# A change to a kernel

A Trainium2 kernel in Tile. Each change is traced through the code before it is run; then its result is given, and at the end why.

## The inputs

From the reference program:

~~~python
kernel_name = 'mk_conv_seq_d2_conv_nhwc256_87b617'
~~~

The reference program's inputs, by name, type and shape:

~~~text
x: float32 [4, 64, 64, 256]
L0_conv_norm_g: float32 [256]
L0_conv_norm_b: float32 [256]
L0_conv_in_proj_W: float32 [256, 768]
L0_conv_fwd_xproj_W: float32 [384, 64]
L0_conv_fwd_dt_W: float32 [48, 384]
L0_conv_fwd_dt_b: float32 [384]
L0_conv_fwd_A_log: float32 [384, 8]
L0_conv_fwd_D: float32 [384]
L0_conv_bwd_xproj_W: float32 [384, 64]
L0_conv_bwd_dt_W: float32 [48, 384]
L0_conv_bwd_dt_b: float32 [384]
L0_conv_bwd_A_log: float32 [384, 8]
L0_conv_bwd_D: float32 [384]
L0_conv_dw_kernel: float32 [3, 3, 1, 384]
L0_conv_pw_W: float32 [384, 384]
L0_conv_gate: float32 [384]
L0_conv_out_W: float32 [384, 256]
L0_conv_norm2_g: float32 [256]
L0_conv_norm2_b: float32 [256]
L0_conv_fuse_W1: float32 [256, 512]
L0_conv_fuse_b1: float32 [512]
L0_conv_fuse_W2: float32 [512, 256]
L0_conv_fuse_b2: float32 [256]
L1_conv_Wf: float32 [256, 32]
L1_conv_bf: float32 [32]
L1_conv_Wg: float32 [256, 32]
L1_conv_bg: float32 [32]
L1_conv_Wh: float32 [256, 256]
L1_conv_bh: float32 [256]
L1_conv_Wo: float32 [256, 256]
L1_conv_bo: float32 [256]
L1_conv_gamma: float32 [1]
~~~

## The kernel

This version passes the check below.

~~~python
from contextlib import ExitStack
import concourse.bass as bass
import concourse.tile as tile
from concourse import mybir
from concourse.masks import make_identity
from concourse._compat import with_exitstack
F32 = mybir.dt.float32
AF = mybir.ActivationFunctionType
ALU = mybir.AluOpType
AX = mybir.AxisListType
PSUM = bass.MemoryType.PSUM
DRAM = bass.MemoryType.DRAM
P = 128
DIM = 256
INNER = 384
NST = 8
RANK = 48
KD = DIM // P
KI = INNER // P
KF = 2 * DIM // P
VBUF = 5
EBUF = 7
ROWS = 8
TOK = 512
CK = DIM // 8
EPS = 1e-5
SHARE = 1.2
RATE = 7.2
_VECS = [
    ("norm_g", KD), ("norm_b", KD), ("norm2_g", KD), ("norm2_b", KD), ("fuse_b1", KF),
    ("dt_b_f", KI), ("dt_b_b", KI), ("D_f", KI), ("D_b", KI), ("gate", KI),
    ("A_f", KI * NST), ("A_b", KI * NST), ("dw", KI * 9), ("bh", KD), ("bf", 1), ("bg", 1), ("gamma", 1),
]
_AT, _n = {}, 0
for _k, _w in _VECS:
    _AT[_k] = (_n, _n + _w)
    _n += _w
NVEC = _n
@with_exitstack
def block_then_attention_kernel(
    ctx: ExitStack,
    tc: tile.TileContext,
    x: bass.AP,
    vecs: bass.AP,
    rows: bass.AP,
    w_in: bass.AP,
    w_x: bass.AP,
    w_dt: bass.AP,
    w_pw: bass.AP,
    w_out: bass.AP,
    w1: bass.AP,
    w2: bass.AP,
    w_f: bass.AP,
    w_g: bass.AP,
    w_h: bass.AP,
    w_o: bass.AP,
    out: bass.AP,
):
    nc = tc.nc
    B, H, W, _ = x.shape
    NBLK = H // ROWS
    N = H * W
    const = ctx.enter_context(tc.tile_pool(name="const", bufs=1))
    dram = ctx.enter_context(tc.tile_pool(name="dram", bufs=1, space=DRAM))
    x1d = [dram.tile([P, 4 * DIM], F32, name=f"x1d{i}") for i in range(B * NBLK)]
    fgd = [dram.tile([P, TOK], F32, name=f"fgd{i}") for i in range(B * NBLK)]
    vod = [dram.tile([P, 4 * (DIM + 1)], F32, name=f"vod{i}") for i in range(B * NBLK)]
    ident = const.tile([P, P], F32, name="ident")
    make_identity(nc, ident)
    vec = const.tile([P, NVEC], F32, name="vec")
    nc.sync.dma_start(out=vec, in_=vecs)
    row = const.tile([P, DIM], F32, name="row")
    nc.scalar.dma_start(out=row, in_=rows[:, 0, :])
    def v(name, i=0, n=1):
        a = _AT[name][0] + i
        return vec[:, a : a + n]
    xv = x.rearrange("b (i wr t2) (wc t1) c -> b i t2 wr wc (t1 c)", t2=2, wr=ROWS // 2, t1=2)
    ov = out.rearrange("b (i wr t2) (wc t1) c -> b i t2 wr wc (t1 c)", t2=2, wr=ROWS // 2, t1=2)
    wp = ctx.enter_context(tc.tile_pool(name="w", bufs=1))
    win = wp.tile([P, KD, 2 * INNER], F32, name="win")
    nc.sync.dma_start(out=win, in_=w_in.rearrange("(k p) f -> p k f", p=P))
    wx = wp.tile([P, KI, P], F32, name="wx")
    nc.scalar.dma_start(out=wx, in_=w_x.rearrange("(k p) f -> p k f", p=P))
    wdt = wp.tile([P, INNER], F32, name="wdt")
    nc.scalar.dma_start(out=wdt, in_=w_dt)
    wpw = wp.tile([P, KI, INNER], F32, name="wpw")
    nc.sync.dma_start(out=wpw, in_=w_pw.rearrange("(k p) f -> p k f", p=P))
    wout = wp.tile([P, KI, DIM], F32, name="wout")
    nc.scalar.dma_start(out=wout, in_=w_out.rearrange("(k p) f -> p k f", p=P))
    wf1 = wp.tile([P, KD, 2 * DIM], F32, name="wf1")
    nc.sync.dma_start(out=wf1, in_=w1.rearrange("(k p) f -> p k f", p=P))
    wf2 = wp.tile([P, KF, DIM], F32, name="wf2")
    nc.scalar.dma_start(out=wf2, in_=w2.rearrange("(k p) f -> p k f", p=P))
    wfg = wp.tile([P, KD, P], F32, name="w_fg")
    for h, src in enumerate((w_f, w_g)):
        nc.scalar.dma_start(
            out=wfg[:, :, 64 * h : 64 * h + 64],
            in_=src.rearrange("(k p) f -> p k f", p=P)[:, :, 64 * h : 64 * h + 64],
        )
    one = ctx.enter_context(tc.tile_pool(name="one", bufs=1))
    two = ctx.enter_context(tc.tile_pool(name="two", bufs=2))
    three = ctx.enter_context(tc.tile_pool(name="three", bufs=3))
    st = ctx.enter_context(tc.tile_pool(name="st", bufs=4))
    vp = ctx.enter_context(tc.tile_pool(name="vp", bufs=VBUF))
    ep = ctx.enter_context(tc.tile_pool(name="ep", bufs=EBUF))
    ps = ctx.enter_context(tc.tile_pool(name="ps", bufs=3, space=PSUM))
    pss = ctx.enter_context(tc.tile_pool(name="pss", bufs=1, space=PSUM))
    pso = ctx.enter_context(tc.tile_pool(name="pso", bufs=1, space=PSUM))
    NKC = N // P
    QB = 256
    NQ = N // P
    NI = NKC // 4
    def bank():
        return ps.tile([P, TOK], F32, tag="ps", name="bank")
    def behind(ins, last):
        if last is not None:
            tc.add_manual_dep(
                ins.ins, last.ins.name,
                mybir.DependencyInfo(mybir.DependencyClass.NoSync, mybir.DependencyReason.DATA), reason="side by side",
            )
        return ins
    turn = [0]
    def aside(shape=(P, TOK)):
        i = turn[0]
        turn[0] = (i + 1) % 4
        return pss.tile(list(shape), F32, tag=f"q{i}", name=f"q{i}")
    def four():
        return [
            pss.tile([P, TOK], F32, tag=f"q{i}", name=f"q{i}") for i in ((turn[0] - 1 - r) % 4 for r in range(4))
        ]
    b_in = wp.tile([P, 2 * KI], F32, name="b_in")
    b_f1 = wp.tile([P, KF], F32, name="b_f1")
    for wt, vb, vg, bt, nf in (
        (win, "norm_b", "norm_g", b_in, 2 * KI),
        (wf1, "norm2_b", "norm2_g", b_f1, KF),
    ):
        pb = bank()
        for f in range(nf):
            for k in range(KD):
                nc.tensor.matmul(
                    pb[:, f : f + 1], lhsT=wt[:, k, f * P : (f + 1) * P], rhs=v(vb, k),
                    start=(k == 0), stop=(k == KD - 1),
                )
        if bt is b_in:
            nc.vector.tensor_copy(bt, pb[:, :nf])
        else:
            nc.vector.tensor_tensor(bt, pb[:, :nf], v("fuse_b1", 0, KF), ALU.add)
        for k in range(KD):
            nc.vector.tensor_scalar(wt[:, k, :], wt[:, k, :], v(vg, k), None, ALU.mult)
    a_sc = wp.tile([P, 2, KI * NST], F32, name="a_sc")
    for d, name in enumerate(("A_f", "A_b")):
        nc.scalar.activation(a_sc[:, d, :], v(name, 0, KI * NST), AF.Exp)
    nc.vector.tensor_scalar(a_sc, a_sc, -1.0, None, ALU.mult)
    dsum = wp.tile([P, KI], F32, name="dsum")
    nc.vector.tensor_tensor(dsum, v("D_f", 0, KI), v("D_b", 0, KI), ALU.add)
    alpha = wp.tile([P, KI], F32, name="alpha")
    nc.scalar.activation(alpha, v("gate", 0, KI), AF.Sigmoid)
    half_a = wp.tile([P, KI], F32, name="half_a")
    nc.vector.tensor_scalar(half_a, alpha, 0.5, None, ALU.mult)
    one_a = wp.tile([P, KI], F32, name="one_a")
    nc.vector.tensor_scalar(one_a, alpha, -1.0, 1.0, ALU.mult, ALU.add)
    b_fg = wp.tile([P, 1], F32, name="b_fg")
    nc.vector.tensor_copy(b_fg[:64, :], v("bf")[:64, :])
    nc.vector.tensor_copy(b_fg[64:, :], v("bg")[64:, :])
    mhalf = wp.tile([P, 4], F32, name="mhalf")
    nc.gpsimd.memset(mhalf, -0.5)
    wv = wp.tile([P, KD, DIM], F32, name="wv")
    bv = wp.tile([P, DIM], F32, name="bv")
    wh = one.tile([P, KD, DIM], F32, tag="ff", name="wh")
    nc.sync.dma_start(out=wh, in_=w_h.rearrange("(k p) f -> p k f", p=P))
    wo = one.tile([P, KD, DIM], F32, tag="zs", name="wo")
    nc.scalar.dma_start(out=wo, in_=w_o.rearrange("(k p) f -> p k f", p=P))
    whT = one.tile([P, KD, DIM], F32, tag="yz", name="whT")
    for k in range(KD):
        pw = bank()
        for j in range(KD):
            nc.tensor.transpose(pw[:, j * P : (j + 1) * P], wh[:, j, k * P : (k + 1) * P], ident)
        nc.scalar.copy(whT[:, k, :], pw[:, :DIM])
    for j in range(KD):
        pw = bank()
        for k in range(KD):
            nc.tensor.matmul(
                pw[:, :DIM], lhsT=whT[:, k, j * P : (j + 1) * P], rhs=wo[:, k, :],
                start=(k == 0), stop=(k == KD - 1),
            )
        nc.vector.tensor_scalar(wv[:, j, :], pw[:, :DIM], v("gamma"), None, ALU.mult)
    bhw = one.tile([P, KD, P], F32, tag="y", name="bhw")
    for k in range(KD):
        nc.vector.tensor_copy(bhw[:, k, :], v("bh", k).to_broadcast([P, P]))
    pb = bank()
    for k in range(KD):
        nc.tensor.matmul(
            pb[:, :DIM], lhsT=bhw[:, k, :], rhs=wo[:, k, :], start=(k == 0), stop=(k == KD - 1)
        )
    bo = one.tile([P, DIM], F32, tag="norm", name="bo")
    nc.scalar.dma_start(out=bo, in_=rows[:, 1, :])
    nc.vector.tensor_tensor(bv, pb[:, :DIM], bo, ALU.add)
    nc.vector.tensor_scalar(bv, bv, v("gamma"), None, ALU.mult)
    xp = wp.tile([P, KI, ROWS + 2, W + 2], F32, name="xp")
    nc.gpsimd.memset(xp, 0.0)
    dw = wp.tile([P, 9, P], F32, name="dw")
    wide = [ep.tile([P, 2 * TOK], F32, tag="eq", name="wide") for _ in range(2)]
    diags = [dw[:, j, :] for j in range(9)] + [t[:, a : a + P] for t in wide for a in range(0, 2 * TOK, P)]
    for j in range(9 * (KI - 1)):
        nc.vector.tensor_scalar(diags[j], ident, v("dw", j), None, ALU.mult)
    heads, steps, us, merged, gates, keys = {}, {}, {}, {}, {}, {}
    ready = {"head": -1, "halo": -1, "tail": -1}
    def layernorm(dst, src):
        stats = st.tile([P, 4, 6], F32, tag="stats", name="stats")
        mv = st.tile([P, 4, 2], F32, tag="mv", name="mv")
        for t in range(4):
            nc.vector.bn_stats(stats[:, t, :], src[:, t, :])
        for t in range(4):
            nc.vector.bn_aggr(mv[:, t, :], stats[:, t, :])
        ve = st.tile([P, 4], F32, tag="ve", name="ve")
        rstd = st.tile([P, 4], F32, tag="rstd", name="rstd")
        nc.gpsimd.tensor_scalar(ve, mv[:, :, 1], EPS, None, ALU.add)
        nc.gpsimd.tensor_tensor(rstd, ve, mhalf, ALU.pow)
        for t in range(4):
            nc.vector.tensor_scalar(
                dst[:, t, :], src[:, t, :], mv[:, t, 0:1], rstd[:, t : t + 1], ALU.subtract, ALU.mult
            )
    def to_channels(dst, src):
        for k in range(KD):
            pt = aside()
            for t in range(4):
                nc.tensor.transpose(pt[:, t * P : (t + 1) * P], src[:, t, k * P : (k + 1) * P], ident)
            nc.scalar.copy(dst[:, k, :], pt)
            yield 0.44
    def load_rows(dst, at):
        b, i = divmod(at, NBLK)
        for t2 in range(2):
            for wr in range(ROWS // 2):
                nc.sync.dma_start(
                    out=dst[wr * 32 : (wr + 1) * 32, 2 * t2 : 2 * t2 + 2, :].rearrange("p t c -> p (t c)"),
                    in_=xv[b, i, t2, wr],
                )
    def load_head(at):
        xt = one.tile([P, 4, DIM], F32, tag="norm", name="xt")
        load_rows(xt, at)
        heads[at] = xt
    def head(at):
        xt = heads.pop(at)
        layernorm(xt, xt)
        yield 5.0
        xnT = two.tile([P, KD, TOK], F32, tag="xnT", name="xnT")
        yield from to_channels(xnT, xt)
        xc = three.tile([P, KI, TOK], F32, tag="xc", name="xc")
        for f in range(KI):
            pp = aside()
            for k in range(KD):
                nc.tensor.matmul(
                    pp, lhsT=win[:, k, f * P : (f + 1) * P], rhs=xnT[:, k, :],
                    start=(k == 0), stop=(k == KD - 1),
                )
            nc.scalar.activation(xc[:, f, :], pp, AF.Identity, bias=b_in[:, f : f + 1])
            yield 1.72
        heads[at] = xnT, xc
        ready["head"] = at
    def gate(at, whole):
        xnT = heads[at][0]
        zs = one.tile([P, KI, TOK], F32, tag="zs", name="zs")
        for f in range(KI):
            pz = aside()
            for k in range(KD):
                nc.tensor.matmul(
                    pz, lhsT=win[:, k, INNER + f * P : INNER + (f + 1) * P], rhs=xnT[:, k, :],
                    start=(k == 0), stop=(k == KD - 1),
                )
            nc.scalar.activation(zs[:, f, :], pz, AF.Silu, bias=b_in[:, KI + f : KI + f + 1])
            if not whole:
                yield 1.72
        gates[at] = zs
        if whole:
            yield 5.2
    def prepare(at):
        _, xc = heads[at]
        pj = aside()
        for k in range(KI):
            nc.tensor.matmul(pj, lhsT=wx[:, k, :], rhs=xc[:, k, :], start=(k == 0), stop=(k == KI - 1))
        proj = one.tile([P, TOK], F32, tag="proj", name="proj")
        nc.scalar.copy(proj, pj)
        yield 2.58
        pbc = aside((P, 4, 2, 64))
        for t in range(4):
            nc.tensor.transpose(pbc[:, t].rearrange("p d e -> p (d e)"), proj[:, t * P : (t + 1) * P], ident)
        bc = two.tile([P, 4, 2, 2 * NST], F32, tag="bc", name="bc")
        nc.vector.tensor_copy(bc, pbc[:, :, :, RANK:])
        cbn = st.tile([P, 8, NST], F32, tag="cbn", name="cbn")
        bc8 = bc.rearrange("p t d e -> p (t d) e")
        nc.vector.tensor_tensor(cbn, bc8[:, :, :NST], bc8[:, :, NST:], ALU.mult)
        cb = st.tile([P, 8], F32, tag="cb", name="cb")
        nc.vector.tensor_reduce(cb, cbn, AX.X, ALU.add)
        yield 1.1
        dts = [two.tile([P, KI, TOK], F32, tag="dt", name="dt") for _ in range(2)]
        for f in range(KI):
            pds = [aside() for _ in range(2)]
            with tc.high_priority():
                last = None
                for d in range(2):
                    last = behind(
                        nc.tensor.matmul(
                            pds[d], lhsT=wdt[64 * d : 64 * d + RANK, f * P : (f + 1) * P],
                            rhs=proj[64 * d : 64 * d + RANK, :], start=True, stop=True,
                        ),
                        last,
                    )
            for d in range(2):
                nc.scalar.activation(
                    dts[d][:, f, :], pds[d], AF.Silu, bias=v("dt_b_b" if d else "dt_b_f", f)
                )
            if at >= NBLK:
                yield 1.1
        steps[at] = bc, cb, dts, {}
        if at < NBLK:
            yield 3.3
            if at > 0:
                yield from gate(at - 1, True)
        decays(at, 0, 0)
    def decays(at, n, d):
        _, _, dts, es = steps[at]
        e = three.tile([P, KI, 3 * P], F32, tag="e", name="e")
        lo = P * (1 - d)
        for f in range(KI):
            nc.scalar.activation(
                e[:, f, :], dts[d][:, f, lo : lo + 3 * P], AF.Exp,
                scale=a_sc[:, d, f * NST + n : f * NST + n + 1],
            )
        es[d, n] = e
    def inputs(at, d):
        _, xc = heads[at]
        dts = steps[at][2]
        u = two.tile([P, 4, INNER], F32, tag="u", name="u")
        for f in range(KI):
            uT = two.tile([P, TOK], F32, tag="uT", name="uT")
            nc.vector.tensor_tensor(uT, dts[d][:, f, :], xc[:, f, :], ALU.mult)
            pu = bank()
            for t in range(4):
                nc.tensor.transpose(pu[:, t * P : (t + 1) * P], uT[:, t * P : (t + 1) * P], ident)
            nc.scalar.copy(u[:, :, f * P : (f + 1) * P], pu.rearrange("p (t c) -> p t c", t=4))
            yield 1.04
        us[at, d] = u
    def scan(at, ensue):
        bc, cb, dts, es = steps[at]
        if at == 0:
            yield from inputs(at, 0)
        yield from inputs(at, 1)
        decays(at, 0, 1)
        u = us[at, 0], us[at, 1]
        y = one.tile([P, 4, INNER], F32, tag="y", name="y")
        for t in range(4):
            nc.scalar.activation(y[:, t, :], u[0][:, t, :], AF.Copy, scale=cb[:, 2 * t : 2 * t + 1])
        for t in range(4):
            nc.vector.scalar_tensor_tensor(
                y[:, t, :], u[1][:, t, :], cb[:, 2 * t + 1 : 2 * t + 2], y[:, t, :], ALU.mult, ALU.add
            )
            if t % 2:
                yield 1.1
        order = ((0, 1, 2, 3), (3, 2, 1, 0))
        hs = {}
        def place(d, j):
            if at < NBLK and (2 * j + d) % 4 == 3:
                return pso.tile([P, TOK], F32, tag="pso", name="pa")
            return bank()
        def turned(d, j):
            n, k = divmod(j, 3)
            off = (order[d][k + 1] - (1 - d)) * P
            pa = place(d, j)
            for f in range(KI):
                nc.tensor.transpose(pa[:, f * P : (f + 1) * P], es[d, n][:, f, off : off + P], ident)
            return pa
        def decayed(d, j, pa):
            n, k = divmod(j, 3)
            t0 = order[d][k]
            p = three.tile([P, INNER], F32, tag="p", name="p")
            if k == 0:
                nc.vector.scalar_tensor_tensor(
                    p, pa[:, :INNER], bc[:, t0, d, n : n + 1], u[d][:, t0, :], ALU.mult, ALU.mult
                )
            else:
                nc.vector.tensor_tensor(p, pa[:, :INNER], hs[d], ALU.mult)
            return p
        def given(d, j, p):
            n, k = divmod(j, 3)
            t = order[d][k + 1]
            nc.vector.scalar_tensor_tensor(
                y[:, t, :], p, bc[:, t, d, NST + n : NST + n + 1], y[:, t, :], ALU.mult, ALU.add
            )
        def carried(d, j, p):
            n, k = divmod(j, 3)
            if k < 2:
                t = order[d][k + 1]
                hs[d] = three.tile([P, INNER], F32, tag="h", name="h")
                nc.vector.scalar_tensor_tensor(
                    hs[d], u[d][:, t, :], bc[:, t, d, n : n + 1], p, ALU.mult, ALU.add
                )
        early = True
        pas = {}
        if early:
            pas[0, 0] = turned(0, 0)
        for j in range(3 * NST + 1):
            n, k = divmod(j, 3)
            first, second = j < 3 * NST, j > 0
            if early and k == 2 and n + 1 < NST:
                decays(at, n + 1, 1)
            if not early and first and k == 0 and n > 0:
                decays(at, n, 1)
            if first and k == 1 and n + 1 < NST:
                decays(at, n + 1, 0)
            if not early:
                if first:
                    pas[0, j] = turned(0, j)
                if second:
                    pas[1, j - 1] = turned(1, j - 1)
            p0 = decayed(0, j, pas.pop((0, j))) if first else None
            p1 = decayed(1, j - 1, pas.pop((1, j - 1))) if second else None
            if first:
                given(0, j, p0)
                if early:
                    if j + 1 < 3 * NST:
                        pas[0, j + 1] = turned(0, j + 1)
                    pas[1, j] = turned(1, j)
                yield 1.3
                carried(0, j, p0)
            if second:
                carried(1, j - 1, p1)
                given(1, j - 1, p1)
            yield 2.0
            if j == 3 * NST - 4:
                ensue = ensue()
            if j >= 3 * NST - 4:
                for cost in ensue:
                    yield cost
                    if j < 3 * NST and cost > 2.0:
                        break
        merged[at] = y
    def halo(at):
        i = at % NBLK
        xc = heads[at][1]
        if i == 0:
            nc.gpsimd.memset(xp[:, :, 0, :], 0.0)
        else:
            nc.scalar.copy(xp[:, :, 0, :], xp[:, :, ROWS, :])
        for f in range(KI):
            for t2 in range(2):
                nc.scalar.copy(
                    xp[:, f, 1 : ROWS + 1, 1 : W + 1].rearrange(
                        "p (wr t2) (wc t1) -> p t2 t1 wr wc", t2=2, t1=2
                    )[:, t2],
                    xc[:, f, t2 * 256 : (t2 + 1) * 256].rearrange("p (t1 wr wc) -> p t1 wr wc", t1=2, wr=ROWS // 2),
                )
        if i == NBLK - 1:
            nc.gpsimd.memset(xp[:, :, ROWS + 1, :], 0.0)
        else:
            xn = heads[at + 1][1]
            for t1 in range(2):
                nc.scalar.copy(
                    xp[:, :, ROWS + 1, 1 : W + 1].rearrange("p f (wc t1) -> p f t1 wc", t1=2)[:, :, t1],
                    xn[:, :, t1 * P : t1 * P + W // 2],
                )
    def merge(at):
        y = merged.pop(at)
        xc = heads[at][1]
        for f in range(KI):
            py = bank()
            for t in range(4):
                nc.tensor.transpose(py[:, t * P : (t + 1) * P], y[:, t, f * P : (f + 1) * P], ident)
            nc.vector.scalar_tensor_tensor(xc[:, f, :], xc[:, f, :], dsum[:, f : f + 1], py, ALU.mult, ALU.add)
            yield 1.1
        for f in range(KI):
            nc.scalar.activation(xc[:, f, :], xc[:, f, :], AF.Copy, scale=half_a[:, f : f + 1])
    def depthwise(ydw, dense, taps):
        for f in range(KI):
            if f < dense:
                pc = aside()
                for tap in range(taps):
                    dy, dx = divmod(tap, 3)
                    nc.tensor.matmul(
                        pc, lhsT=diags[9 * f + tap], rhs=xp[:, f, dy : dy + ROWS, dx : dx + W],
                        start=(tap == 0), stop=(tap == taps - 1),
                    )
                    if tap % 3 == 2:
                        yield 2.6
                if taps == 9:
                    nc.scalar.copy(ydw[:, f, :], pc)
                    continue
            o = ydw[:, f, :].rearrange("p (r c) -> p r c", r=ROWS)
            for tap in range(taps if f < dense else 0, 9):
                dy, dx = divmod(tap, 3)
                x_tap = xp[:, f, dy : dy + ROWS, dx : dx + W]
                w_tap = v("dw", 9 * f + tap)
                if tap == 0:
                    nc.vector.tensor_scalar(o, x_tap, w_tap, None, ALU.mult)
                elif f < dense and tap == taps:
                    nc.vector.scalar_tensor_tensor(
                        o, x_tap, w_tap, pc.rearrange("p (r c) -> p r c", r=ROWS), ALU.mult, ALU.add
                    )
                else:
                    nc.vector.scalar_tensor_tensor(o, x_tap, w_tap, o, ALU.mult, ALU.add)
                if tap % 3 == 2:
                    yield 2.0
    ydws = {}
    def conv(at):
        b = at // NBLK
        ydw = one.tile([P, KI, TOK], F32, tag="ff", name="ydw")
        ydws[at] = ydw
        yield from depthwise(ydw, KI - 1 if b == 0 else 1, 9 if b == 0 else 7)
    def next_head(at):
        if at + 1 < LAST:
            yield from head(at + 1)
        halo(at)
        ready["halo"] = at
        yield 0.0
    def tail(at):
        b, i = divmod(at, NBLK)
        zs, s, ydw = gates.pop(at), heads.pop(at)[1], ydws.pop(at)
        xo = one.tile([P, 4, DIM], F32, tag="xo", name="xo")
        load_rows(xo, at)
        yz = one.tile([P, KI, TOK], F32, tag="yz", name="yz")
        for f in range(KI):
            pw = aside()
            for k in range(KI):
                nc.tensor.matmul(
                    pw, lhsT=wpw[:, k, f * P : (f + 1) * P], rhs=ydw[:, k, :],
                    start=(k == 0), stop=(k == KI - 1),
                )
            for t2 in range(2):
                nc.scalar.activation(
                    yz[:, f, t2 * 256 : (t2 + 1) * 256].rearrange("p (t1 wr wc) -> p t1 wr wc", t1=2, wr=ROWS // 2),
                    pw.rearrange("p (wr t2 wc t1) -> p t2 t1 wr wc", wr=ROWS // 2, t2=2, t1=2)[:, t2],
                    AF.Gelu,
                )
            yield 2.58
        for f in range(KI):
            nc.vector.scalar_tensor_tensor(
                yz[:, f, :], yz[:, f, :], one_a[:, f : f + 1], s[:, f, :], ALU.mult, ALU.add
            )
            nc.vector.tensor_tensor(yz[:, f, :], yz[:, f, :], zs[:, f, :], ALU.mult)
            yield 1.3
        for t2 in range(2):
            po = aside((P, 2, DIM))
            for t1 in range(2):
                t = 2 * t2 + t1
                for k in range(KI):
                    nc.tensor.matmul(
                        po[:, t1, :], lhsT=yz[:, k, t * P : (t + 1) * P], rhs=wout[:, k, :],
                        start=(k == 0), stop=(k == KI - 1),
                    )
            nc.vector.tensor_tensor(xo[:, 2 * t2 : 2 * t2 + 2, :], po, xo[:, 2 * t2 : 2 * t2 + 2, :], ALU.add)
            yield 3.2
        h2 = one.tile([P, 4, DIM], F32, tag="norm", name="h2")
        layernorm(h2, xo)
        yield 5.0
        for t in range(4):
            nc.gpsimd.tensor_tensor(xo[:, t, :], xo[:, t, :], row, ALU.add)
        h2T = one.tile([P, KD, TOK], F32, tag="yz", name="h2T")
        yield from to_channels(h2T, h2)
        if at + 3 < LAST:
            load_head(at + 3)
        ff = one.tile([P, KF, TOK], F32, tag="ff", name="ff")
        for f in range(KF):
            pf = aside()
            for k in range(KD):
                nc.tensor.matmul(
                    pf, lhsT=wf1[:, k, f * P : (f + 1) * P], rhs=h2T[:, k, :],
                    start=(k == 0), stop=(k == KD - 1),
                )
            nc.scalar.activation(ff[:, f, :], pf, AF.Gelu, bias=b_f1[:, f : f + 1])
            yield 1.72
        for t2 in range(2):
            pq = aside((P, 2, DIM))
            for t1 in range(2):
                t = 2 * t2 + t1
                for k in range(KF):
                    nc.tensor.matmul(
                        pq[:, t1, :], lhsT=ff[:, k, t * P : (t + 1) * P], rhs=wf2[:, k, :],
                        start=(k == 0), stop=(k == KF - 1),
                    )
            nc.vector.tensor_tensor(xo[:, 2 * t2 : 2 * t2 + 2, :], pq, xo[:, 2 * t2 : 2 * t2 + 2, :], ALU.add)
            yield 4.0
        nc.sync.dma_start(out=x1d[at], in_=xo.rearrange("p t c -> p (t c)"))
        yield 0.0
        xT = one.tile([P, KD, TOK], F32, tag="ff", name="xT")
        yield from to_channels(xT, xo)
        pf = aside()
        for k in range(KD):
            nc.tensor.matmul(pf, lhsT=wfg[:, k, :], rhs=xT[:, k, :], start=(k == 0), stop=(k == KD - 1))
        fg = two.tile([P, TOK], F32, tag="uT", name="fg")
        nc.scalar.activation(fg, pf, AF.Identity, bias=b_fg)
        nc.sync.dma_start(out=fgd[at], in_=fg)
        yield 1.72
        vst = one.tile([P, 4, DIM + 1], F32, tag="yz", name="vst")
        nc.gpsimd.memset(vst[:, :, DIM : DIM + 1], 1.0)
        for t in range(4):
            po = aside()
            for k in range(KD):
                nc.tensor.matmul(
                    po[:, :DIM], lhsT=xT[:, k, t * P : (t + 1) * P], rhs=wv[:, k, :],
                    start=(k == 0), stop=(k == KD - 1),
                )
            nc.vector.tensor_tensor(vst[:, t, :DIM], po[:, :DIM], bv, ALU.add)
            yield 1.2
        nc.sync.dma_start(out=vod[at], in_=vst.rearrange("p t c -> p (t c)"))
    LAST = B * NBLK
    def side(at):
        if at == 0:
            yield from next_head(0)
            load_head(2)
            return
        if at >= NBLK:
            yield from weave(conv(at - 1), 24.0, gate(at - 1, False), 5.2)
        else:
            yield from conv(at - 1)
        yield from weave(tail(at - 1), 46.0, next_head(at), 14.0)
        ready["tail"] = at - 1
    def weave(a, na, b, nb):
        da, db, ga, gb = 0.0, 0.0, True, True
        while ga or gb:
            if ga and (not gb or da * nb <= db * na):
                c = next(a, None)
                if c is None:
                    ga = False
                    continue
                da += c
            else:
                c = next(b, None)
                if c is None:
                    gb = False
                    continue
                db += c
            yield c
    def first_layer():
        beside = []
        def more():
            while beside:
                cost = next(beside[0], None)
                if cost is not None:
                    return cost
                beside.pop(0)
            return None
        def drain(what, at):
            while ready[what] < at:
                cost = more()
                if cost is None:
                    break
                yield cost
        load_head(0)
        yield from head(0)
        load_head(1)
        yield from prepare(0)
        for at in range(LAST):
            beside.append(side(at))
            def ensue():
                if at + 1 < LAST:
                    yield from drain("head", at + 1)
                    yield from prepare(at + 1)
            credit = 0.0
            for cost in scan(at, ensue):
                yield cost
                credit += SHARE * cost
                while credit > 0.0:
                    cost = more()
                    if cost is None:
                        break
                    credit -= cost
                    yield cost
            yield from drain("halo", at)
            if at + 1 < LAST:
                yield from inputs(at + 1, 0)
            yield from merge(at)
        yield from drain("tail", LAST - 2)
        yield from conv(LAST - 1)
        yield from gate(LAST - 1, False)
        yield from tail(LAST - 1)
        ready["tail"] = LAST - 1
    layer = first_layer()
    gqs, vts, quarters = {}, {}, {}
    def quarter(b, pool, tag):
        fQ = pool.tile([P, N // 4], F32, tag=tag, name="fQ")
        for i in range(NBLK):
            nc.sync.dma_start(
                out=fQ[CK * (i % 4) : CK * (i % 4 + 1), (i // 4) * TOK : (i // 4 + 1) * TOK],
                in_=fgd[b * NBLK + i][:CK, :],
            )
        quarters[b] = fQ
    def load_queries(b, q):
        gq = two.tile([P, P], F32, tag="gq", name="gq")
        i, t = divmod(q, 4)
        for r in range(4):
            nc.sync.dma_start(
                out=gq[CK * r : CK * (r + 1), :], in_=fgd[b * NBLK + i][64 : 64 + CK, t * P : (t + 1) * P]
            )
        gqs[b, q] = gq
    def load_values(b, q, n):
        vt = vp.tile([P, 2, DIM + 1], F32, tag="vt", name="vt")
        a = 2 * (n % 2) * (DIM + 1)
        nc.sync.dma_start(
            out=vt.rearrange("p t c -> p (t c)"), in_=vod[b * NBLK + n // 2][:, a : a + 2 * (DIM + 1)]
        )
        vts[b, q, n] = vt
    def weights(b, q, es):
        fQ, gq = quarters[b], gqs.pop((b, q))
        mx = one.tile([P, TOK], F32, tag="mx", name="mx")
        for g in range(2):
            pr = four()
            with tc.high_priority():
                last = None
                for s in range(4):
                    at = g * TOK + s * P
                    for r in range(4):
                        ins = nc.tensor.matmul(
                            pr[r][:, s * P : (s + 1) * P], lhsT=fQ[CK * r : CK * (r + 1), at : at + P],
                            rhs=gq[CK * r : CK * (r + 1), :], start=True, stop=True,
                        )
                        last = behind(ins, last)
            for a in range(2):
                e = ep.tile([P, 2, TOK], F32, tag="eq", name="eq")
                for j in range(2):
                    nc.scalar.copy(e[:, j, :], pr[2 * a + j])
                es.append(e)
            yield
            for r in range(4):
                e = es[2 * g + r // 2]
                if g == 0 and r == 0:
                    nc.vector.tensor_tensor(mx, e[:, 0, :], e[:, 1, :], ALU.max)
                elif g == 1 or r > 1:
                    nc.vector.tensor_tensor(mx, mx, e[:, r % 2, :], ALU.max)
            if g == 0:
                yield
        nc.vector.tensor_tensor(mx[:, :QB], mx[:, :QB], mx[:, QB:], ALU.max)
        yield
        pm = aside()
        for c in range(2):
            nc.tensor.transpose(pm[:, c * P : (c + 1) * P], mx[:, c * P : (c + 1) * P], ident)
        nm = st.tile([P, 1], F32, tag="nm", name="nm")
        nc.vector.tensor_reduce(nm, pm[:, :QB], AX.X, ALU.max, negate=True)
        nmb = two.tile([P, P], F32, tag="nb", name="nmb")
        nc.vector.tensor_copy(nmb, nm.to_broadcast([P, P]))
        pn = aside()
        nc.tensor.transpose(pn[:, :P], nmb, ident)
        nb = two.tile([P, P], F32, tag="nb", name="nb")
        nc.scalar.copy(nb, pn[:, :P])
        yield
        for n, e in enumerate(es):
            e8 = e.rearrange("p r (s q) -> p (r s) q", s=4)
            nc.vector.tensor_tensor(e8, e8, nb.unsqueeze(1).broadcast_to([P, 8, P]), ALU.add)
            nc.scalar.activation(e, e, AF.Exp)
            yield
    debt = [0.0]
    def fill(us):
        debt[0] += us
        while debt[0] > 0:
            cost = next(layer, None)
            if cost is None:
                debt[0] = 0.0
                break
            debt[0] -= cost
    def until(at):
        while ready["tail"] < at and next(layer, None) is not None:
            pass
    SLOTS = (
        (three, "xc"), (three, "e"), (two, "u"), (two, "dt"), (one, "y"), (one, "yz"), (three, "xc"), (three, "e"),
        (three, "xc"), (three, "e"), (two, "u"), (two, "dt"), (two, "xnT"), (two, "xnT"), (one, "ff"), (one, "zs"),
    )
    def load_late_queries(b, q):
        gq = three.tile([P, QB], F32, tag="h", name="gq")
        for r in range(4):
            nc.sync.dma_start(
                out=gq[CK * r : CK * (r + 1), :],
                in_=fgd[b * NBLK + q // 2][64 : 64 + CK, (q % 2) * QB : (q % 2 + 1) * QB],
            )
        gqs[b, q] = gq
    def load_late_values(b, q, n):
        g, r = divmod(n, 4)
        vt = vp.tile([P, 2, DIM + 1], F32, tag="vt", name="vt")
        a = 2 * (g % 2) * (DIM + 1)
        nc.sync.dma_start(
            out=vt.rearrange("p t c -> p (t c)"),
            in_=vod[b * NBLK + 4 * (g // 2) + r][:, a : a + 2 * (DIM + 1)],
        )
        vts[b, q, n] = vt
    def late_weights(b, q, odd, es):
        if b not in quarters:
            quarter(b, one, "norm" if b % 2 else "xo")
        fQ, gq = quarters[b], gqs.pop((b, q))
        mx = two.tile([P, 2, QB], F32, tag="uT", name="mx")
        for g in range(4):
            pr = four()
            for s in range(2):
                at = (g // 2) * TOK + (2 * (g % 2) + s) * P
                for r in range(4):
                    nc.tensor.matmul(
                        pr[r][:, s * QB : (s + 1) * QB], lhsT=fQ[CK * r : CK * (r + 1), at : at + P],
                        rhs=gq[CK * r : CK * (r + 1), :], start=True, stop=True,
                    )
            for a in range(2):
                pool, tag = SLOTS[8 * odd + 2 * g + a]
                e = pool.tile([P, 2, 2, QB], F32, tag=tag, name="eT")
                for j in range(2):
                    nc.scalar.copy(e[:, j], pr[2 * a + j].rearrange("p (s q) -> p s q", s=2))
                if g == 0 and a == 0:
                    nc.vector.tensor_tensor(mx, e[:, 0], e[:, 1], ALU.max)
                else:
                    for j in range(2):
                        nc.vector.tensor_tensor(mx, mx, e[:, j], ALU.max)
                es.append(e)
                yield
        yield
        yield
        both = one.tile([P, 2, QB], F32, tag="mx", name="m2")
        m2, nb = both[:, 0, :], both[:, 1, :]
        nc.vector.tensor_tensor(m2, mx[:, 0, :], mx[:, 1, :], ALU.max)
        pm = aside()
        for c in range(2):
            nc.tensor.transpose(pm[:, c * P : (c + 1) * P], m2[:, c * P : (c + 1) * P], ident)
        nm = st.tile([P, 2], F32, tag="nm", name="nm")
        nc.vector.tensor_reduce(
            nm, pm[:, :QB].rearrange("p (c k) -> p c k", c=2), AX.X, ALU.max, negate=True
        )
        wide = three.tile([P, 2, P], F32, tag="p", name="nmb")
        for c in range(2):
            nc.vector.tensor_copy(wide[:, c, :], nm[:, c : c + 1].to_broadcast([P, P]))
        yield
        pn = aside()
        for c in range(2):
            nc.tensor.transpose(pn[:, c * P : (c + 1) * P], wide[:, c, :], ident)
        nc.scalar.copy(nb, pn[:, :QB])
        for n, e in enumerate(es):
            e4 = e.rearrange("p r s q -> p (r s) q")
            nc.vector.tensor_tensor(e4, e4, nb.unsqueeze(1).broadcast_to([P, 4, QB]), ALU.add)
            nc.scalar.activation(e, e, AF.Exp)
            if n % 2:
                yield
    def outcome(b, q, res, sums):
        i, t = divmod(q, 4)
        for c, acc in enumerate(sums):
            rg = st.tile([P, 1], F32, tag="rg", name="rg")
            nc.vector.reciprocal(rg, acc[:, DIM : DIM + 1])
            nc.vector.scalar_tensor_tensor(res[:, c, :], acc[:, :DIM], rg, res[:, c, :], ALU.mult, ALU.add)
        a = (t % 2) * DIM
        for wr in range(ROWS // 2):
            nc.sync.dma_start(
                out=ov[b, i, t // 2, wr][:, a : a + len(sums) * DIM],
                in_=res[wr * 32 : (wr + 1) * 32].rearrange("p t c -> p (t c)"),
            )
    def load_rest(b, q, pool, tag, n):
        i, t = divmod(q, 4)
        res = pool.tile([P, n, DIM], F32, tag=tag, name="res")
        nc.sync.dma_start(
            out=res.rearrange("p t c -> p (t c)"), in_=x1d[b * NBLK + i][:, t * DIM : (t + n) * DIM]
        )
        return res
    def attend_late(b, q, odd, es, beside, after):
        res = load_rest(b, 2 * q, one, "proj", 2)
        first = bank() if odd else pso.tile([P, TOK], F32, tag="pso", name="acc")
        sums = [first, bank()]
        for n in range(16):
            if n + 4 < 16:
                load_late_values(b, q, n + 4)
            elif after:
                load_late_values(*after, n + 4 - 16)
            g, r = divmod(n, 4)
            e, vt = es[2 * g + r // 2], vts.pop((b, q, n))
            for s in range(2):
                for c in range(2):
                    nc.tensor.matmul(
                        sums[c][:, : DIM + 1], lhsT=e[:, r % 2, s, c * P : (c + 1) * P], rhs=vt[:, s, :],
                        start=(n == 0 and s == 0), stop=(n == 15 and s == 1),
                    )
            if beside:
                next(beside, None)
        outcome(b, 2 * q, res, sums)
    def attend(b, q, es, own, beside, following):
        res = load_rest(b, q, two, "res", 1)
        acc = pso.tile([P, TOK], F32, tag="pso", name="acc")
        for k in range(NI):
            for h in range(2):
                n = 2 * k + h
                if n + 4 < 2 * NI:
                    load_values(b, q, n + 4)
                else:
                    following(n + 4 - 2 * NI)
                vt = vts.pop((b, q, n))
                for s in range(2):
                    a = (2 * h + s) * P
                    nc.tensor.matmul(
                        acc[:, : DIM + 1], lhsT=es[k // 2][:, k % 2, a : a + P], rhs=vt[:, s, :],
                        start=(n == 0 and s == 0), stop=(n == 2 * NI - 1 and s == 1),
                    )
            next(own, None)
            next(beside, None)
            fill(RATE)
        outcome(b, q, res, [acc])
    def ensuing(b, q):
        a = b * (NQ // 2) + q + 1
        return divmod(a, NQ // 2) if a < B * NQ // 2 else None
    def twice(pieces):
        while True:
            for _ in range(2):
                if next(pieces, 0) == 0:
                    return
            yield
    until(NBLK - 1)
    quarter(0, one, "fQ")
    load_queries(0, 0)
    for n in range(4):
        load_values(0, 0, n)
    es = []
    own = weights(0, 0, es)
    for _ in own:
        fill(RATE)
    a = 0
    while True:
        b, q = divmod(a, NQ)
        b1, q1 = divmod(a + 1, NQ)
        if q1 == 0:
            until((b1 + 1) * NBLK - 1)
        ahead = []
        late = ready["tail"] == LAST - 1 and q1 % 2 == 0
        if late:
            n0 = (b1, q1 // 2)
            load_late_queries(*n0)
            beside = twice(late_weights(*n0, 0, ahead))
            attend(b, q, es, own, beside, lambda n: load_late_values(*n0, n))
            es = ahead
            break
        if q1 == 0:
            quarter(b1, one, "fQ")
        load_queries(b1, q1)
        beside = weights(b1, q1, ahead)
        attend(b, q, es, own, beside, lambda n: load_values(b1, q1, n))
        es, own = ahead, beside
        a += 1
    odd, block = 0, n0
    while block:
        after = ensuing(*block)
        beside, ahead = None, []
        if after:
            load_late_queries(*after)
            beside = late_weights(*after, 1 - odd, ahead)
        attend_late(*block, odd, es, beside, after)
        odd, block, es = 1 - odd, after, ahead
def _chunks(a, n):
    import numpy as np
    a = np.asarray(a)
    return a.reshape(n, P, -1).transpose(1, 0, 2).reshape(P, -1)
def _layout(i):
    import numpy as np
    L0 = {k[8:]: np.asarray(v) for k, v in i.items() if k.startswith("L0_conv_")}
    L1 = {k[8:]: np.asarray(v) for k, v in i.items() if k.startswith("L1_conv_")}
    def twice(bias, extra):
        t = np.zeros((P, 1), np.float32)
        for r in (0, 64):
            t[r : r + CK, 0] = bias
            t[r + CK, 0] = extra
        return t
    def wide(w):
        t = np.zeros((DIM, P), np.float32)
        t[:, 0:CK] = w
        t[:, 64 : 64 + CK] = w
        return t
    cols = {
        "norm_g": _chunks(L0["norm_g"], KD),
        "norm_b": _chunks(L0["norm_b"], KD),
        "norm2_g": _chunks(L0["norm2_g"], KD),
        "norm2_b": _chunks(L0["norm2_b"], KD),
        "fuse_b1": _chunks(L0["fuse_b1"], KF),
        "dt_b_f": _chunks(L0["fwd_dt_b"], KI),
        "dt_b_b": _chunks(L0["bwd_dt_b"], KI),
        "D_f": _chunks(L0["fwd_D"], KI),
        "D_b": _chunks(L0["bwd_D"], KI),
        "gate": _chunks(L0["gate"], KI),
        "A_f": _chunks(L0["fwd_A_log"], KI),
        "A_b": _chunks(L0["bwd_A_log"], KI),
        "dw": _chunks(L0["dw_kernel"].reshape(9, INNER).T, KI),
        "bh": _chunks(L1["bh"], KD),
        "bf": twice(L1["bf"], 1.0),
        "bg": twice(L1["bg"], 0.0),
        "gamma": np.broadcast_to(L1["gamma"].reshape(1, 1), (P, 1)),
    }
    w_dt = np.zeros((P, INNER), np.float32)
    w_dt[0:RANK] = L0["fwd_dt_W"]
    w_dt[64 : 64 + RANK] = L0["bwd_dt_W"]
    return {
        "x": np.asarray(i["x"]),
        "vecs": np.concatenate([cols[k] for k, _ in _VECS], axis=1),
        "rows": np.broadcast_to(np.stack([L0["fuse_b2"], L1["bo"]])[None], (P, 2, DIM)),
        "w_in": L0["in_proj_W"],
        "w_x": np.concatenate([L0["fwd_xproj_W"], L0["bwd_xproj_W"]], axis=1),
        "w_dt": w_dt,
        "w_pw": L0["pw_W"],
        "w_out": L0["out_W"],
        "w1": L0["fuse_W1"],
        "w2": L0["fuse_W2"],
        "w_f": wide(L1["Wf"]),
        "w_g": wide(L1["Wg"]),
        "w_h": L1["Wh"],
        "w_o": L1["Wo"],
    }
def kernel(**inputs):
    import numpy as _np
    import concourse.bacc as _bacc
    import concourse.tile as _tile
    from concourse import mybir as _mybir
    from concourse.bass_utils import run_bass_kernel_spmd as _run
    nc = _bacc.Bacc("TRN2", target_bir_lowering=False, num_devices=1)
    arrays, args = {}, []
    for name, a in _layout(inputs).items():
        a = _np.ascontiguousarray(a)
        arrays[f"in_{name}_dram"] = a
        args.append(
            nc.dram_tensor(f"in_{name}_dram", a.shape, _mybir.dt.from_np(a.dtype), kind="ExternalInput").ap()
        )
    shape = inputs["x"].shape
    args.append(nc.dram_tensor("out_0_dram", shape, _mybir.dt.float32, kind="ExternalOutput").ap())
    with _tile.TileContext(nc) as tc:
        block_then_attention_kernel(tc, *args)
    r = _run(nc, [arrays], core_ids=[0])
    return r.results[0]["out_0_dram"]
~~~

## The check

Each version is built for the chip and then run in the instruction-level simulator with its race detector on. The run must end, and the outputs must be finite and agree with the reference within bounds. A version can fail by a data race, a semaphore race, a deadlock, NaN or inf, wrong values, a read of memory that it has not written, or a refusal by the build. The simulator fills memory that was never written with NaN and refuses most reads of bytes that still belong to an earlier tile. Tile gives a tile its slot at its first write; tiles of one tag take their slots in the order in which the code first writes them, while other ready work may be reordered; a deadlock over slots is found when the kernel is built. The race detector takes semaphore waits and drains, with what follows from them, as order. Queue order serves between TensorE's matmuls and transposes, except in the row-tile case below; on another engine it does not order a compute instruction's write after an earlier compute instruction's read, whatever the distance. It also counts as data races, when nothing orders them, two engines on one PSUM bank and 32-partition quadrant, reads included; two matmuls from different row tiles of one tiling mode into one bank and quadrant; and two Pool instructions in which different Q7 cores both read or both write the same 16 partitions, the cores being counted from each operand's start partition. A wait on an engine's compute instruction covers its earlier compute instructions. Most reads of SBUF or PSUM bytes last written under another tensor's name are refused, padding included.

## Change 1, to the kernel above

~~~diff
--- before.py
+++ after.py
@@ -19,7 +19,7 @@
 KI = INNER // P
 KF = 2 * DIM // P
 VBUF = 5
-EBUF = 7
+EBUF = 6
 ROWS = 8
 TOK = 512
 CK = DIM // 8
@@ -100,6 +100,7 @@
     one = ctx.enter_context(tc.tile_pool(name="one", bufs=1))
     two = ctx.enter_context(tc.tile_pool(name="two", bufs=2))
     three = ctx.enter_context(tc.tile_pool(name="three", bufs=3))
+    four_ = ctx.enter_context(tc.tile_pool(name="four", bufs=4))
     st = ctx.enter_context(tc.tile_pool(name="st", bufs=4))
     vp = ctx.enter_context(tc.tile_pool(name="vp", bufs=VBUF))
     ep = ctx.enter_context(tc.tile_pool(name="ep", bufs=EBUF))
@@ -245,7 +246,7 @@
         yield 5.0
         xnT = two.tile([P, KD, TOK], F32, tag="xnT", name="xnT")
         yield from to_channels(xnT, xt)
-        xc = three.tile([P, KI, TOK], F32, tag="xc", name="xc")
+        xc = four_.tile([P, KI, TOK], F32, tag="xc", name="xc")
         for f in range(KI):
             pp = aside()
             for k in range(KD):
@@ -502,7 +503,7 @@
     ydws = {}
     def conv(at):
         b = at // NBLK
-        ydw = one.tile([P, KI, TOK], F32, tag="ff", name="ydw")
+        ydw = one.tile([P, KI, TOK], F32, tag="ydw", name="ydw")
         ydws[at] = ydw
         yield from depthwise(ydw, KI - 1 if b == 0 else 1, 9 if b == 0 else 7)
     def next_head(at):
@@ -601,18 +602,27 @@
             nc.vector.tensor_tensor(vst[:, t, :DIM], po[:, :DIM], bv, ALU.add)
             yield 1.2
         nc.sync.dma_start(out=vod[at], in_=vst.rearrange("p t c -> p (t c)"))
+        ready["tail"] = at
     LAST = B * NBLK
     def side(at):
         if at == 0:
             yield from next_head(0)
             load_head(2)
             return
-        if at >= NBLK:
-            yield from weave(conv(at - 1), 24.0, gate(at - 1, False), 5.2)
+        if at <= NBLK:
+            if at == NBLK:
+                yield from weave(conv(at - 1), 24.0, gate(at - 1, False), 5.2)
+            else:
+                yield from conv(at - 1)
+            yield from weave(tail(at - 1), 46.0, next_head(at), 14.0)
+        elif at == NBLK + 1:
+            yield from onward(at)
         else:
-            yield from conv(at - 1)
-        yield from weave(tail(at - 1), 46.0, next_head(at), 14.0)
-        ready["tail"] = at - 1
+            yield from weave(tail(at - 2), 46.0, onward(at), 43.0)
+    def onward(at):
+        yield from conv(at - 1)
+        yield from gate(at - 1, False)
+        yield from next_head(at)
     def weave(a, na, b, nb):
         da, db, ga, gb = 0.0, 0.0, True, True
         while ga or gb:
@@ -672,7 +682,6 @@
         yield from conv(LAST - 1)
         yield from gate(LAST - 1, False)
         yield from tail(LAST - 1)
-        ready["tail"] = LAST - 1
     layer = first_layer()
     gqs, vts, quarters = {}, {}, {}
     def quarter(b, pool, tag):
@@ -759,8 +768,8 @@
         while ready["tail"] < at and next(layer, None) is not None:
             pass
     SLOTS = (
-        (three, "xc"), (three, "e"), (two, "u"), (two, "dt"), (one, "y"), (one, "yz"), (three, "xc"), (three, "e"),
-        (three, "xc"), (three, "e"), (two, "u"), (two, "dt"), (two, "xnT"), (two, "xnT"), (one, "ff"), (one, "zs"),
+        (four_, "xc"), (three, "e"), (two, "u"), (two, "dt"), (one, "y"), (one, "yz"), (four_, "xc"), (three, "e"),
+        (four_, "xc"), (three, "e"), (two, "u"), (two, "dt"), (two, "xnT"), (two, "xnT"), (one, "ff"), (one, "zs"),
     )
     def load_late_queries(b, q):
         gq = three.tile([P, QB], F32, tag="h", name="gq")
~~~

### Trace

1. The diff, in order.
   - `EBUF` 7 to 6: pool `ep`, tag "eq", 4096 bytes a slot.
   - New SBUF pool `four_` with bufs=4.
   - `xc` moves from `three` to `four_`: 3 slots become 4.
   - `ydw` moves from tag "ff" to a new tag "ydw" in `one`.
   - `tail` sets `ready["tail"] = at` itself.
   - `side` is rewritten: from `at == NBLK + 1` on, tails lag by two. `onward` holds conv, gate and next_head.
   - The final `ready["tail"] = LAST - 1` goes.
   - `SLOTS` names `four_` for "xc".

2. Shapes come first. A tap of ROWS x W fills `pc` of 512 columns, so W = 64. `late_weights` reads `fQ` up to column 512+384+128 = 1024 = N/4, so N = 4096 and NBLK = 8. The input x is [4, 64, 64, 256], so B = 4 and LAST = 32.

3. Does `EBUF` 6 starve the attention? `attend` holds four tiles in `es`, and `weights` for the next q takes two at g=0, making six. At trip k=2 its g=1 pair is created. The first takes the slot of `es[0]`, last read at k=1. The second needs `es[1]`, read at k=2 and k=3, and the k=3 matmul is in the code after the copy. That matmul needs only `vt`, `acc` and the finished exp of `es[1]`, none of which needs the waiting copy, so other ready work goes ahead. The two `wide` tiles holding diags 9 to 17 are last used by conv(7), since b=1 uses dense=1 and diags 0 to 6 from `dw`. No cycle appears here.

4. Do "xc" slots and readers agree? `xc` is first written by `head`, read by prepare, inputs, halo, merge (which also writes it in place) and `tail` (as `s`). With the tail two behind, xc(8), xc(9), xc(10) and xc(11) can be live in side(10), which is four. `SLOTS` uses "xc" only through `four_`. The size is 3x512x4 = 6144, above the late tile's 4096. This closes.

5. Is the single "ydw" slot safe? In side(10), tail(8) and onward(10) interleave. tail(8) emits its first `pw` matmuls before conv(9) starts. conv(9) puts its f=0 taps in `pc`, yielding after taps 2 and 5, and only then writes ydw(9). By costs of 2.58 and 2.6, the three `pw` groups reading ydw(8) are emitted close to that point. Tile makes the first write of ydw(9) wait for ydw(8)'s release. The `pw` tiles take other q banks, so no loop is seen.

6. Is `heads[11]` loaded before head(11)? tail(8) calls `load_head(11)` at a cost of about 24 of 46. onward(10) reaches next_head after conv and gate, at about 24 + 5 of 43. Tail cost 24 corresponds to onward cost about 22.4, so the load comes first. head(10) was loaded by tail(7). This closes.

7. Which tails are emitted? side(1) to side(8) emit tail(0) to tail(7). side(9) is `onward(9)` with no tail. side(10) emits tail(8), a middle side(12) emits tail(10), and side(31) emits tail(29). After the loop `yield from drain("tail", LAST - 2)` asks for 30, but `beside` holds nothing that makes tail(30). `more()` returns None and the drain breaks. Then come conv(31), gate(31) and `tail(LAST - 1)`, which is tail(31), setting ready to 31. So tail(30) is never emitted.

8. What follows from that? `x1d[30]`, `fgd[30]` and `vod[30]` are never written. `quarter(3, ...)` reads `fgd[24 + 6]`, the late values read `vod[30]`, and `load_rest` reads `x1d[30]`. These would be reads of DRAM that nothing wrote, certain on every schedule, if the kernel gets that far.

9. Does the kernel still fit? The Trainium skill's SBUF page gives 224 KiB less 16 KiB of scratch, about 208 KiB per partition. Sum of the old version, rounding each tile to 32 bytes:
   - const: 512 + 448 + 1024 = 1984.
   - wp: 6144+1536+1536+4608+3072+4096+4096+1024 = 26112. The small tiles take 448. wv, bv, xp, dw take 2048+1024+7936+4608 = 15616. Total 42176.
   - one: ff 8192, zs, yz, y 6144 each, norm 4096, proj 2048, xo 4096, mx 2048, fQ 4096 = 43008.
   - two: xnT 8192, bc 1024, dt 12288, u 12288, uT 4096, gq 1024, nb 1024, res 2048 = 41984.
   - three: xc 18432, e 13824, p 4608, h 4608 = 41472.
   - st: 544x4 = 2176. vp: 2080x5 = 10400. ep: 4096x7 = 28672.
   
   The total is 211872, which leaves about 1,000 bytes and agrees with the passing version.

10. The new sum. ep falls by 4096. "xc" gains one slot of 6144. "ydw" adds 6144, and "ff" gives nothing back, because `ff` is [P, 4, 512] = 8192 and still sets that tag's size. Net growth is 8192, giving 220064, which is about 7,100 above that limit of about 208 KiB. Rounding cannot cover this: slack was at most about 1 KiB plus padding. The tags share no slots across pools, and all the pools stay open until the kernel ends through `ctx`.

11. Weighing. Two faults are certain: the pools exceed SBUF by about 7 KB, and tail(30) is missing so block 30's DRAM tiles are read unwritten. Space is settled while the kernel is built, before any simulated read. The forecast is a refusal by the build for lack of SBUF, with the unwritten read behind it.

Verdict before the run: the build refuses it (chance of passing: 2 in 100).

### Result

The version was refused by the build.

~~~text
ValueError: Not enough space for pool "ep" with 24 kb per partition, max_allocated=0 in MemoryType.SB. There was 16.9375 kb per partition left
  Pool allocated at kernel.py:106
  line 1026, in kernel: block_then_attention_kernel(tc, *args)
~~~

## Trying a fix

Steps 9 and 10 found it: pool "ep" asks 24 KiB where 16.9375 remain, 7232 bytes short. A repair must free that without merging "ydw" or dropping the fourth "xc". Step 7's missing tail(30), hidden behind the refusal, gets a generator in `beside`.

~~~diff
--- before.py
+++ after.py
@@ -20,5 +20,5 @@
 KF = 2 * DIM // P
 VBUF = 5
-EBUF = 6
+EBUF = 5
 ROWS = 8
 TOK = 512
@@ -102,5 +102,5 @@
     three = ctx.enter_context(tc.tile_pool(name="three", bufs=3))
     four_ = ctx.enter_context(tc.tile_pool(name="four", bufs=4))
-    st = ctx.enter_context(tc.tile_pool(name="st", bufs=4))
+    st = ctx.enter_context(tc.tile_pool(name="st", bufs=3))
     vp = ctx.enter_context(tc.tile_pool(name="vp", bufs=VBUF))
     ep = ctx.enter_context(tc.tile_pool(name="ep", bufs=EBUF))
@@ -374,5 +374,5 @@
             n, k = divmod(j, 3)
             t0 = order[d][k]
-            p = three.tile([P, INNER], F32, tag="p", name="p")
+            p = two.tile([P, INNER], F32, tag="p", name="p")
             if k == 0:
                 nc.vector.scalar_tensor_tensor(
@@ -392,5 +392,5 @@
             if k < 2:
                 t = order[d][k + 1]
-                hs[d] = three.tile([P, INNER], F32, tag="h", name="h")
+                hs[d] = two.tile([P, INNER], F32, tag="h", name="h")
                 nc.vector.scalar_tensor_tensor(
                     hs[d], u[d][:, t, :], bc[:, t, d, n : n + 1], p, ALU.mult, ALU.add
@@ -679,4 +679,5 @@
                 yield from inputs(at + 1, 0)
             yield from merge(at)
+        beside.append(tail(LAST - 2))
         yield from drain("tail", LAST - 2)
         yield from conv(LAST - 1)
@@ -773,5 +774,5 @@
     )
     def load_late_queries(b, q):
-        gq = three.tile([P, QB], F32, tag="h", name="gq")
+        gq = two.tile([P, QB], F32, tag="h", name="gq")
         for r in range(4):
             nc.sync.dma_start(
@@ -827,5 +828,5 @@
             nm, pm[:, :QB].rearrange("p (c k) -> p c k", c=2), AX.X, ALU.max, negate=True
         )
-        wide = three.tile([P, 2, P], F32, tag="p", name="nmb")
+        wide = two.tile([P, 2, P], F32, tag="p", name="nmb")
         for c in range(2):
             nc.vector.tensor_copy(wide[:, c, :], nm[:, c : c + 1].to_broadcast([P, P]))
~~~

"p" and "h" with two slots free 3072 bytes and `st` frees 544, so 20960 remain for an "ep" of 20480. At most two "p" and two "h" tiles are live. tail(30) now runs before conv(31). The risk is EBUF 5: a copy in `weights` waits for the k=5 matmul, yet none of that matmul's inputs needs the waiting copy, so no cycle is expected. The new interleaving of tails remains unproven. Chance of passing: 77 in 100.

The patched version deadlocked.

~~~text
DeadlockException: Deadlock detected!
Tile xo_10298 (needed by I-10299, InstDMACopy from kernel.py::235) is waiting for a slot of tag 'xo' (without tag= or offset=, a tile's tag is its name) of pool 'one' (bufs=1); all of that tag's slots are held by xo_8964.
Tile gq_9881 (needed by I-9882, InstDMACopy from kernel.py::700) is waiting for a slot of tag 'gq' (without tag= or offset=, a tile's tag is its name) of pool 'two' (bufs=2); all of that tag's slots are held by gq_9067, gq_9449.
Tile ydw_9006 (needed by I-9171, InstTensorScalarPtr from kernel.py::494) is waiting for a slot of tag 'ydw' (without tag= or offset=, a tile's tag is its name) of pool 'one' (bufs=1); all of that tag's slots are held by ydw_7980.
[cut]
~~~

### A second try, on top of the first

The build now reaches scheduling, so the space fault is gone and an ordering fault that it hid shows. ydw_9006 wants the slot of ydw_7980, whose readers are the `pw` matmuls of `tail(at - 2)`. The weave opens conv's `pc` after only the first of three `pw` groups. `fill` can stop there, and `weights` then calls `four()`, which needs every q bank. Likely in the cut part: `four()` waits for the bank of `pc`, the instruction that empties `pc` waits for "ydw", and a remaining `pw` waits for a bank behind `four()`. That closes a cycle, and the xo and gq waits follow. The new weave line set it off. A repair can emit all `pw` groups before `pc` opens; a second "ydw" slot has no room beside the fourth "xc".

~~~diff
--- before.py
+++ after.py
@@ -619,5 +619,8 @@
             yield from onward(at)
         else:
-            yield from weave(tail(at - 2), 46.0, onward(at), 43.0)
+            behind_two = tail(at - 2)
+            for _ in range(KI):
+                yield next(behind_two)
+            yield from weave(behind_two, 38.0, onward(at), 43.0)
     def onward(at):
         yield from conv(at - 1)
~~~

Three steps of the tail emit all KI `pw` groups, so the write of "ydw" waits only for earlier code and `pc` can always empty. The rest still interleaves: `load_head` comes at about 16 of 38, before conv and gate end at 24 of 43, and "zs" is read before the next gate. Space is unchanged. EBUF 5 stays the main risk, because a copy out of `four()` waits for a later attention matmul. Chance of passing: 76 in 100.

The patched version passed the check.

The run confirms that the pools fit and that no deadlock is left; the patched version was not run on a chip. It cures the lack of space, the missing `tail(30)` and the deadlock. "Likely in the cut part" was a guess at left-out lines. "dropping the fourth "xc"" is no condition: `tail(8)` last reads xc(8) before `head(11)` writes. Given up are one slot each of "eq", "p", "h" and each `st` tag, and the `pw` overlap. `tail(LAST - 2)` runs unwoven; no run tested it alone.

## Why change 1 failed

One rule decides the refusal, and a second the deadlock behind it. A pool must fit in what the earlier pools leave; the Trainium skill's SBUF page gives the limit of about 208 KiB. Before the change "ydw" cost nothing, because it shared "ff", whose size `ff` sets at 8192, and about 1 KiB stayed free.

The second rule concerns the rotating PSUM banks. An instruction that empties a bank must not wait for a slot whose readers still need banks claimed later in the code, if those readers need the held bank, or wait for their banks behind code in between, such as `four()`, that needs the held bank. Before the change `tail(at - 2)` was complete when `conv(at - 1)` began, so every reader of the old `ydw` already had its bank. The lag of two wove them together and removed that protection. That a cycle of this kind closed through `four()` fits the printed waits and the pass, but the lines that would show it were left out.

On a chip. The build refuses this version, so no program exists and nothing reaches a chip.

The trace in hindsight. Steps 9 and 10 decided the refusal. Their sum gives about 7,100 bytes over; the message implies 7232.

Step 5 is false in "so no loop is seen". It weighs one tail against one conv and leaves out the attention code that `fill` lets in between two yields, where `four()` claims all q banks. The first patched build deadlocked on the "ydw" slot, and the patched version, with all `pw` groups emitted first, passed.

Step 6 is false in "about 24 + 5 of 43". The printed yields give conv(9) 19.2 and the gate 5.16, so next_head is reached at about 24.4. The load in tail(8) still comes first.

Step 4 shows no need for the fourth slot in "can be live in side(10), which is four". tail(8) last reads xc(8) at a cost of about 11.6, while xc(11) is first written in head(11), beyond 29 of onward(10). By the order of the code three slots would do there.

Step 7 recounts: the missing tail is `tail(LAST - 2)`. No run showed its unwritten read, since the first patch already emitted tail(30).

To carry over. When a change splits a tile off a shared tag or adds a slot in a kernel with about 1 KiB of SBUF free, re-add every pool in bytes. When it also weaves two stages, check, at each yield where other code can claim the same PSUM banks, that whatever empties a held bank waits for no reader that has yet to claim one.
